# A change to a kernel

A Trainium2 kernel in Tile for eight cores. Each change is traced through the code before it is run; then its result is given, and at the end why.

## The inputs

From the reference program:

~~~python
kernel_name = 'mk_vit_tower_d1_tok_img768_r4_924ded'
~~~

The reference program's inputs, by name, type and shape, before any split over the cores:

~~~text
x: bfloat16 [8, 3, 128, 128]
L0_tok_gamma: bfloat16 [3840]
L0_tok_beta: bfloat16 [3840]
L0_tok_W: bfloat16 [3840, 192]
L0_tok_b: bfloat16 [192]
L0_attn_W_in: bfloat16 [902, 192]
L0_attn_conv_w: bfloat16 [512, 1, 4]
L0_attn_conv_b: bfloat16 [512]
L0_attn_dt_bias: bfloat16 [6]
L0_attn_A_log: bfloat16 [6]
L0_attn_D_param: bfloat16 [6]
L0_attn_norm_w: bfloat16 [384]
L0_attn_W_out: bfloat16 [192, 384]
L0_ffn_Ws: bfloat16 [192, 9]
L0_ffn_bs: bfloat16 [9]
L0_ffn_W1: bfloat16 [9, 192, 768]
L0_ffn_b1: bfloat16 [9, 768]
L0_ffn_W2: bfloat16 [9, 768, 192]
L0_ffn_b2: bfloat16 [9, 192]
~~~

## The kernel

This version passes the check below.

~~~python
from concourse import mybir, bass
import contextlib
F32 = mybir.dt.float32
BF = mybir.dt.bfloat16
U32 = mybir.dt.uint32
AF = mybir.ActivationFunctionType
OP = mybir.AluOpType
AX = mybir.AxisListType
ET = mybir.EngineType
def input_shard_spec():
    return {"x": (("core_a", "core_b", "hbm"), None, None, None)}
def bc(ap, axis, n):
    a = ap.unsqueeze(axis)
    shape = list(a.shape)
    shape[axis] = n
    return a.broadcast_to(shape)
def kernel(tc, ins, outs):
    nc = tc.nc
    ins = {k: v[tuple([slice(None)] * len(v.shape))] for k, v in ins.items()}
    x = ins["x"]
    out = outs[0][:, :, :]
    EPS = 1e-5
    es = contextlib.ExitStack()
    with es:
        cp = es.enter_context(tc.sbuf_pool(name="const", bufs=1))
        wk = es.enter_context(tc.sbuf_pool(name="work", bufs=1))
        ps = es.enter_context(tc.psum_pool(name="ps", bufs=1))
        es.enter_context(tc.manual_schedule(engines={ET.PE, ET.Activation, ET.SP, ET.DVE, ET.Pool}))
        mm, act, dve, pool, sp_q = nc.tensor.matmul, nc.scalar, nc.vector, nc.gpsimd, nc.sync
        def sb(shape, dt, name, p=wk):
            return p.tile(shape, dt, name=name)
        def zero(eng, ap2d):
            eng.memset(ap2d.bitcast(U32), 0)
        pa = ps.tile([128, 512], F32, name="pa")
        pb = ps.tile([128, 512], F32, name="pb")
        pc = ps.tile([128, 512], F32, name="pc")
        pd = ps.tile([128, 512], F32, name="pd")
        px_pool = contextlib.ExitStack()
        pxp = px_pool.enter_context(tc.psum_pool(name="pxp", bufs=1))
        pX = pxp.tile([128, 4, 2, 256], F32, name="pX")
        Xa = sb([128, 3, 3, 128], BF, "Xa")
        Xb = sb([128, 2, 3, 128], BF, "Xb")
        Wz = sb([128, 3, 192], BF, "Wz", cp)
        Wx = sb([128, 4, 192], BF, "Wx", cp)
        cwr = sb([128, 2048], BF, "cwr", cp)
        cwB = sb([128, 4, 512], BF, "cwB", cp)
        WxT0 = sb([128, 512], BF, "WxT0", cp)
        WxT1 = sb([64, 512], BF, "WxT1", cp)
        Wt = sb([128, 30, 192], BF, "Wt", cp)
        gb = sb([128, 2, 30], BF, "gb", cp)
        Wo = sb([128, 384], BF, "Wo", cp)
        Wo2 = sb([64, 384], BF, "Wo2", cp)
        w1 = sb([128, 5, 3, 768], BF, "w1", cp)
        B1 = sb([128, 384], BF, "B1", cp)
        w2 = sb([128, 9, 6, 192], BF, "w2", cp)
        Wdt = sb([6, 192], BF, "Wdt", cp)
        trow = sb([66, 192], BF, "trow", cp)
        WcT0 = sb([128, 4, 512], BF, "WcT0", cp)
        WcT1 = sb([65, 4, 512], BF, "WcT1", cp)
        WzT0 = sb([128, 384], BF, "WzT0", cp)
        WzT1 = sb([65, 384], BF, "WzT1", cp)
        WdtT0 = sb([128, 6], BF, "WdtT0", cp)
        WdtT1 = sb([65, 6], BF, "WdtT1", cp)
        Alog = sb([128, 6], BF, "Alog", cp)
        Dp = sb([128, 6], BF, "Dp", cp)
        nw = sb([128, 384], BF, "nw", cp)
        Ws = sb([64, 3, 9], BF, "Ws", cp)
        bsB = sb([128, 9], BF, "bsB", cp)
        b2 = sb([128, 192], BF, "b2", cp)
        Win = ins["L0_attn_W_in"]
        W1, W2 = ins["L0_ffn_W1"], ins["L0_ffn_W2"]
        KC = [0, 6, 12, 18, 23, 27, 30]
        def tokrows(t, width, c0, cn):
            return bass.AP(t.tensor, t.offset + c0, [[30 * width, 8], [240 * width, 16], [1, cn]])
        xh = x[0].rearrange("c h w -> h c w")
        zz = sb([128, 512], BF, "zz", cp)
        ones = sb([128, 132], BF, "ones", cp)
        zero(dve, zz[:])
        dve.memset(ones[:], 1.0)
        dve.memset(Xa[:, 1, :, 0:1], 0.0)
        dve.memset(Xa[:, 2, :, 127:128], 0.0)
        zero(dve, B1[:])
        zero(dve, b2[:])
        sp_q.dma_start(out=Xa[:, 0], in_=xh)
        act.preload_act_table_set("natural_log_exp_and_others")
        act.dma_start(out=cwr[0:128:32, :], in_=ins["L0_attn_conv_w"].rearrange("c o k -> o (c k)").broadcast_to([4, 2048]))
        for i in range(6):
            if i == 0:
                sp_q.dma_start(out=Wx[:], in_=Win[384:896, :].rearrange("(p j) m -> p j m", j=4))
            sp_q.dma_start(out=Wt[:, KC[i]:KC[i + 1], :], in_=tokrows(ins["L0_tok_W"], 192, KC[i] * 192, (KC[i + 1] - KC[i]) * 192))
        sp_q.dma_start(out=Wz[:], in_=Win[0:384, :].rearrange("(p j) m -> p j m", j=3))
        sp_q.dma_start(out=Wo[:], in_=ins["L0_attn_W_out"][0:128, :])
        sp_q.dma_start(out=Wo2[:], in_=ins["L0_attn_W_out"][128:192, :])
        for sl, e0 in enumerate([0, 2, 4, 5, 7]):
            if e0 == 4:
                for h in range(2):
                    sp_q.dma_start(out=w1[64 * h:64 * h + 64, sl, :, 384 * h:384 * h + 384], in_=W1[4, :, 384 * h:384 * h + 384].rearrange("(p c) f -> p c f", c=3))
            else:
                sp_q.dma_start(out=w1[:, sl].rearrange("p c f -> p (c f)"), in_=W1[e0:e0 + 2].rearrange("e (p c) f -> (e p) (c f)", c=3))
            if e0 == 0:
                sp_q.dma_start(out=Ws[:], in_=ins["L0_ffn_Ws"].rearrange("(p c) e -> p c e", c=3))
                for h in range(2):
                    sp_q.dma_start(out=B1[64 * h:64 * h + 18, 0:384], in_=ins["L0_ffn_b1"].rearrange("e (h f) -> (e h) f", h=2))
                sp_q.dma_start(out=b2[0:9, :], in_=ins["L0_ffn_b2"])
        for e in range(9):
            sp_q.dma_start(out=w2[:, e].rearrange("p (a i) d -> p a (i d)", i=3), in_=W2[e].rearrange("(a p i) d -> p a (i d)", a=2, i=3))
        act.dma_start(out=gb[:, 0], in_=tokrows(ins["L0_tok_gamma"], 1, 0, 30))
        act.dma_start(out=gb[:, 1], in_=tokrows(ins["L0_tok_beta"], 1, 0, 30))
        dve.memset(trow[64:66, :], 0.0)
        Xq = sb([128, 3, 128], BF, "Xq")
        def asel(o, i, pattern, base, cm, cmp, fill=0.0):
            pool.affine_select(out=o, in_=i, pattern=pattern, base=base, channel_multiplier=cm, compare_op=cmp, fill=fill)
        def warm(n, N=512, o=None):
            for _ in range(n):
                mm((pc if o is None else o)[:, 0:N], lhsT=zz[:, 0:128], rhs=zz[:, 0:N], start=True, stop=True)
        def warm128(n, o):
            warm(4 * n, 128, o)
        warm(4)
        warm(1, 256)
        def taps(k, o):
            mm(o[:], lhsT=ones[32 * k:32 * k + 1, 0:128], rhs=cwr[32 * k:32 * k + 1, k:2048:4], start=True, stop=True, tile_position=(32 * k, 0))
        identP = sb([128, 132], BF, "identP", cp)
        ident = identP[:, 2:130]
        xG = sb([128, 30, 64], BF, "xG")
        onef = sb([128, 8], F32, "onef", cp)
        mk = sb([128, 2, 8], F32, "mk", cp)
        mkb = sb([128, 2, 8], BF, "mkb", cp)
        mt = sb([128, 2, 8], F32, "mt", cp)
        own = mk[:, 1]
        pool.memset(onef[:], 1.0)
        asel(identP[:], ones[:], [[-1, 132]], 2, 1, OP.is_equal)
        for d, o in enumerate([pc, pd]):
            mm(o[:, 0:384], lhsT=identP[:, 1 + 2 * d:129 + 2 * d], rhs=Xa[:, 0].rearrange("p c w -> p (c w)"), start=True, stop=True)
        act.copy(Xb[:, 0].rearrange("p c w -> p (c w)"), pc[:, 0:384])
        asel(own, onef[:], [[-16, 8]], 0, 1, OP.is_ge)
        asel(own, own, [[16, 8]], 15, -1, OP.is_ge)
        asel(mt[:, 0], onef[:], [[-16, 8]], 1, 1, OP.is_ge)
        asel(mt[:, 0], mt[:, 0], [[16, 8]], 14, -1, OP.is_ge)
        asel(mt[:, 1], onef[:], [[-16, 8]], -1, 1, OP.is_ge)
        asel(mt[:, 1], mt[:, 1], [[16, 8]], 16, -1, OP.is_ge)
        pool.memset(xG[:].bitcast(U32)[:, :, 1:32], 0)
        pool.dma_start(out=Wdt[:], in_=Win[896:902, :])
        pool.dma_start(out=trow[65:66, :], in_=ins["L0_tok_b"].unsqueeze(0))
        pool.dma_start(out=WdtT1[64:65, :], in_=ins["L0_attn_dt_bias"].unsqueeze(0))
        pool.dma_start(out=WcT1[64:65, :, :], in_=bc(ins["L0_attn_conv_b"].unsqueeze(0), 1, 4))
        pool.dma_start(out=Alog[:], in_=ins["L0_attn_A_log"].partition_broadcast(128))
        pool.dma_start(out=nw[:], in_=ins["L0_attn_norm_w"].partition_broadcast(128))
        pool.dma_start(out=bsB[:], in_=ins["L0_ffn_bs"].partition_broadcast(128))
        pool.dma_start(out=Dp[:], in_=ins["L0_attn_D_param"].partition_broadcast(128))
        uT0 = sb([128, 67], BF, "uT0")
        uT1 = sb([65, 67], BF, "uT1")
        pool.memset(uT0[:, 0:3], 0.0)
        pool.memset(uT1[0:64, 0:3], 0.0)
        pool.memset(uT1[64:65, :], 0.25)
        zero(pool, WzT1[64:65, :])
        vT = sb([128, 3, 64], BF, "vT")
        J = sb([128, 32], BF, "J", cp)
        T = sb([128, 2, 240], BF, "T", cp)
        zero(dve, T[:].rearrange("p a m -> p (a m)"))
        onec = sb([128, 1], F32, "onec", cp)
        epst = sb([64, 1], F32, "epst", cp)
        st = sb([64, 2], BF, "st")
        xT = sb([128, 30, 64], BF, "xT")
        dve.memset(onec[:], 1.0)
        dve.memset(epst[:], EPS)
        dve.tensor_tensor(J[:], ident[:, 0:32], ident[:, 32:64], OP.add)
        dve.tensor_tensor(J[:], J[:], ident[:, 64:96], OP.add)
        dve.tensor_tensor(T[:, :, 112:128], J[:].rearrange("p (a h) -> p a h", a=2), ident[:, 96:128].rearrange("p (a h) -> p a h", a=2), OP.add)
        dve.tensor_copy(Xa[:, 1, :, 1:128], Xa[:, 0, :, 0:127])
        dve.tensor_copy(Xa[:, 2, :, 0:127], Xa[:, 0, :, 1:128])
        dve.tensor_tensor(Xq[:], Xa[:, 0], Xa[:, 0], OP.mult)
        dve.tensor_tensor(mkb[:, 1], mt[:, 0], mt[:, 1], OP.add)
        dve.tensor_copy(mkb[:, 0], own)
        dve.tensor_tensor(mk[:, 0], own, mkb[:, 1], OP.add)
        dve.tensor_copy(Xb[:, 1].rearrange("p c w -> p (c w)"), pd[:, 0:384])
        def patch(X, c0, n, a):
            ps0 = X[:].ap[0][0]
            for i in range(2):
                for c in range(4):
                    for g in range(4):
                        bb = X[32 * g:32 * g + 32, 0, 0, 0:1]
                        mov = bass.AP(bb.tensor, bb.offset + 4 * c + 2 * i, [[ps0, 32], [128, n], [1, 2], [16, 8]])
                        mm(pX[32 * c:32 * c + 32, g, a, c0 * 16:(c0 + n) * 16], lhsT=T[32 * g:32 * g + 32, a, 112 - 16 * i:144 - 16 * i], rhs=mov, start=(i == 0), stop=(i == 1), tile_position=(32 * g, 32 * c))
        pS = pX[:, 0, :, 240:256].rearrange("p d (f t) -> p d f t", f=2)
        Lk = sb([128, 2, 2, 8, 8], F32, "Lk")
        patch(Xa, 0, 9, 0)
        patch(Xa, 0, 9, 1)
        act.copy(xG[:, :, 0:2], gb[:].rearrange("p t k -> p k t"))
        pxt0 = pa[:, 0:256].bitcast(BF)
        pxt1 = pc[0:64, 0:256].bitcast(BF)
        for j in range(4):
            nc.tensor.transpose(pxt0[:, j * 128:(j + 1) * 128], Wx[:, j, 0:128], ident)
        act.copy(WxT0[:].rearrange("m (p j) -> m j p", j=4), pxt0.rearrange("m (j p) -> m j p", j=4))
        patch(Xb, 9, 6, 0)
        patch(Xb, 9, 6, 1)
        for d, src in enumerate([Xa[:, 0], Xq[:]]):
            for c in range(3):
                mm(pS[:, d].rearrange("p f t -> p (f t)"), lhsT=src[:, c, :], rhs=mkb[:].rearrange("p f t -> p (f t)"), start=(c == 0), stop=(c == 2))
        for j in range(4):
            nc.tensor.transpose(pxt1[:, j * 128:(j + 1) * 128], Wx[:, j, 128:192], ident)
        act.copy(WxT1[:].rearrange("m (p j) -> m j p", j=4), pxt1.rearrange("m (j p) -> m j p", j=4))
        taps(1, pd)
        act.copy(cwB[:, 1], pd[:])
        e2 = sb([64, 1], F32, "e2")
        nmu = sb([64, 1], F32, "nmu")
        nvar = sb([64, 1], F32, "nvar")
        lnv = sb([64, 1], F32, "lnv")
        rstd0 = sb([64, 1], F32, "rstd0")
        ev0 = sb([64, 1], F32, "ev0")
        pXv = pX[:].rearrange("p g a c -> p (g a) c")[:, :, 0:240].rearrange("p r (k b w) -> p b k r w", b=2, w=8)
        P = pa[0:64, 256:448]
        def evac(k0, k1):
            if k0 < 15 < k1:
                evac(k0, 15)
                evac(15, k1)
                return
            b = k0 // 15
            o = xT[:, k0:k1, 0:64].rearrange("p k (r w) -> p k r w", w=8)
            dve.tensor_tensor(o, pXv[:, b, k0 - b * 15:k1 - b * 15], bc(bc(gb[:, 0, k0:k1], 2, 8), 3, 8), OP.mult)
        def gm(k):
            mm(pb[64:128, 0:192], lhsT=xG[:, k, :], rhs=Wt[:, k, :], start=(k == 0), stop=(k == 29))
        def pmm(c):
            for k in range(KC[c], KC[c + 1]):
                if k + 3 < 30:
                    gm(k + 3)
                mm(P, lhsT=xT[:, k, 0:64], rhs=Wt[:, k, :], start=(k == 0), stop=False)
        pst = pd[:, 128:160].bitcast(BF)
        stT = sb([66, 64], BF, "stT")
        gbw = sb([66, 192], BF, "gbw")
        for k in range(3):
            gm(k)
        evac(0, 3)
        evac(3, KC[1])
        evac(KC[1], KC[2])
        for d in range(2):
            dve.tensor_tensor(Lk[:, d], bc(pS[:, d], 3, 8), bc(mk[:], 2, 8), OP.mult)
        evac(KC[2], KC[3])
        pool.tensor_tensor(WcT1[0:64, 1], WxT1[:], cwB[0:64, 1], OP.mult)
        pmm(0)
        pmm(1)
        for d in range(2):
            for f in range(2):
                mm(pd[0:64, d:d + 1], lhsT=Lk[:, d, f].rearrange("p a b -> p (a b)"), rhs=onec[:], start=(f == 0), stop=(f == 1))
        pmm(2)
        U = sb([128, 64], BF, "U", cp)
        Ls = sb([128, 64], BF, "Ls", cp)
        expA = sb([128, 3], F32, "expA")
        UA = sb([128, 3, 64], F32, "UA", cp)
        DI = sb([128, 3, 64], BF, "DI", cp)
        for r in range(2):
            hf = slice(r * 64, r * 64 + 64)
            asel(U[hf], ones[hf, 0:64], [[1, 64]], 0, -1, OP.is_ge)
            asel(Ls[hf], ones[hf, 0:64], [[-1, 64]], 0, 1, OP.is_gt)
        evac(KC[3], KC[4])
        evac(KC[4], KC[5])
        evac(KC[5], KC[6])
        px_pool.close()
        ps2 = es.enter_context(tc.psum_pool(name="ps2", bufs=1))
        put = ps2.tile([128, 512], F32, name="put")
        junk = ps2.tile([128, 512], F32, name="junk")
        pe_ = ps2.tile([128, 512], F32, name="pe_")
        pf_ = ps2.tile([128, 512], F32, name="pf_")
        pmm(3)
        taps(0, junk)
        taps(2, pe_)
        taps(3, pf_)
        dve.tensor_scalar(nmu[:], pd[0:64, 0:1], -1.0 / 3840, None, OP.mult)
        dve.tensor_scalar(e2[:], pd[0:64, 1:2], 1.0 / 3840, EPS, OP.mult, OP.add)
        dve.tensor_scalar(st[:, 0:1], pd[0:64, 0:1], -1.0 / 3840, None, OP.mult)
        dve.scalar_tensor_tensor(nvar[:], nmu[:], nmu[:], e2[:], OP.mult, OP.subtract)
        act.activation(lnv[:], nvar[:], AF.Ln, scale=-1.0)
        act.activation(st[:, 1:2], lnv[:], AF.Exp, scale=0.5)
        act.activation(rstd0[:], lnv[:], AF.Exp, scale=-0.5)
        dve.tensor_tensor(WcT0[:, 1], WxT0[:], cwB[:, 1], OP.mult)
        dve.tensor_copy(cwB[:, 0], junk[:])
        act.copy(cwB[:, 2], pe_[:])
        act.copy(cwB[:, 3], pf_[:])
        pool.tensor_tensor(WcT1[0:64, 0], WxT1[:], cwB[0:64, 0], OP.mult)
        pool.tensor_tensor(WcT1[0:64, 2], WxT1[:], cwB[0:64, 2], OP.mult)
        dve.tensor_scalar(ev0[:], nvar[:], -EPS, None, OP.mult)
        for r in range(2):
            hf = slice(r * 64, r * 64 + 64)
            act.activation(expA[hf], Alog[hf, r:6:2], AF.Exp)
        pool.tensor_scalar(WdtT1[64:65, :], WdtT1[64:65, :], 4.0, None, OP.mult)
        pool.tensor_scalar(expA[:], expA[:], -1.0, None, OP.mult)
        pool.tensor_tensor(UA[:], bc(expA[:], 2, 64), bc(U[:], 1, 3), OP.mult)
        pool.tensor_tensor(Wo[:], Wo[:], nw[:], OP.mult)
        pmm(4)
        nc.tensor.transpose(pst[64:66, :], st[:], ident[0:64, 0:64], tile_position=(0, 64))
        dve.tensor_copy(stT[64:66, :], pst[64:66, :])
        pmm(5)
        dve.tensor_tensor(gbw[64:66, :], pb[64:66, 0:192], trow[64:66, :], OP.add)
        dve.tensor_tensor(WcT0[:, 0], WxT0[:], cwB[:, 0], OP.mult)
        pzt0 = pd[:, 0:192].bitcast(BF)
        pzt1 = pc[0:64, 256:448].bitcast(BF)
        for j in range(3):
            nc.tensor.transpose(pzt1[:, j * 128:(j + 1) * 128], Wz[:, j, 128:192], ident[:])
        mm(P, lhsT=stT[64:66, :], rhs=gbw[64:66, :], start=False, stop=True)
        halves = [slice(0, 64), slice(64, 128)]
        bn = sb([64, 6], F32, "bn")
        mv = sb([64, 2], F32, "mv")
        l1 = sb([64, 1], F32, "l1")
        r1 = sb([64, 1], F32, "r1")
        u = sb([64, 192], BF, "u")
        dr1 = sb([64, 64], BF, "dr1")
        h0 = sb([64, 192], F32, "h0")
        dve.bn_stats(bn[:], P)
        dve.bn_aggr(mv[:], bn[:])
        for j in range(3):
            nc.tensor.transpose(pzt0[:, j * 128:(j + 1) * 128], Wz[:, j, 0:128], ident[:])
        pwd = pd[:, 256:288].bitcast(BF)
        nc.tensor.transpose(pwd[:, 0:6], Wdt[:, 0:128], ident[0:6, 0:6])
        nc.tensor.transpose(pwd[0:64, 8:14], Wdt[:, 128:192], ident[0:6, 0:6])
        warm128(3, pe_)
        act.copy(WzT1[0:64, :].rearrange("m (p j) -> m j p", j=3), pzt1.rearrange("m (j p) -> m j p", j=3))
        act.activation(l1[:], mv[:, 1:2], AF.Ln, bias=ev0[:])
        act.activation(r1[:], l1[:], AF.Exp, scale=-0.5)
        dve.tensor_scalar(u[:], P, mv[:, 0:1], None, OP.subtract)
        act.activation(h0[:], P, AF.Copy, scale=rstd0[:])
        dve.tensor_copy(WdtT0[:], pwd[:, 0:6])
        dve.tensor_copy(WdtT1[0:64, :], pwd[0:64, 8:14])
        dve.tensor_scalar(dr1[:], ident[0:64, 0:64], r1[:], None, OP.mult)
        mm(put[:, 0:64], lhsT=u[:, 0:128], rhs=dr1[:], start=True, stop=True)
        mm(junk[0:64, 64:128], lhsT=u[:, 128:192], rhs=dr1[:], start=True, stop=True)
        warm128(1, pe_)
        act.copy(uT0[:, 3:67], put[:, 0:64])
        act.copy(uT1[0:64, 3:67], junk[0:64, 64:128])
        dve.tensor_tensor(WcT0[:, 2], WxT0[:], cwB[:, 2], OP.mult)
        dve.tensor_tensor(WcT0[:, 3], WxT0[:], cwB[:, 3], OP.mult)
        dve.tensor_tensor(WcT1[0:64, 3], WxT1[:], cwB[0:64, 3], OP.mult)
        act.copy(WzT0[:].rearrange("m (p j) -> m j p", j=3), pzt0.rearrange("m (j p) -> m j p", j=3))
        U0 = uT0[:, 3:67]
        U1 = uT1[:, 3:67]
        pdt = put[:, 64:67]
        pBC = pf_[:, 0:64]
        px = pc[:, 0:192]
        pz = pb[:, 256:448]
        pseg = junk[:, 128:320]
        pG = pf_[:, 128:192]
        def pairs(o, terms, first=True, last=True):
            for i, (l, w) in enumerate(terms):
                for r in range(2):
                    mm(o[halves[r]], lhsT=l, rhs=w(r), start=(first and i == 0), stop=(last and i == len(terms) - 1))
        pairs(pdt, [(U0, lambda r: WdtT0[:, r:6:2]), (U1, lambda r: WdtT1[:, r:6:2])])
        def xw(k, wc):
            return lambda r: wc[:, k, 0:384].rearrange("p (h two c) -> p two h c", two=2, c=64)[:, r]
        for k in range(4):
            mm(pBC, lhsT=WcT0[:, k, 384:512], rhs=uT0[:, k:k + 64], start=(k == 0), stop=False)
        for k in range(4):
            mm(pBC, lhsT=WcT1[:, k, 384:512], rhs=uT1[:, k:k + 64], start=False, stop=(k == 3))
        for j in range(3):
            mm(pb[:, 256 + j * 64:320 + j * 64], lhsT=WzT0[:, j * 128:(j + 1) * 128], rhs=U0, start=True, stop=False)
            mm(pb[:, 256 + j * 64:320 + j * 64], lhsT=WzT1[:, j * 128:(j + 1) * 128], rhs=U1, start=False, stop=True)
        pairs(px, [(uT0[:, k:k + 64], xw(k, WcT0)) for k in range(4)], last=False)
        pairs(px, [(uT1[:, k:k + 64], xw(k, WcT1)) for k in range(4)], first=False)
        dta = sb([128, 3], F32, "dta")
        dte = sb([128, 3], F32, "dte")
        dtl = sb([128, 3], F32, "dtl")
        dt = sb([128, 3], F32, "dt")
        rA = sb([128, 3, 64], BF, "rA")
        Udt = sb([128, 3, 64], F32, "Udt")
        def sig(src, n, name):
            e = sb([128, n], F32, name)
            dve.tensor_scalar(e[:], src, -1.0, 60.0, OP.mult, OP.min)
            return e
        def ex(e):
            act.activation(e[:], e[:], AF.Exp)
        def ln1(e):
            act.activation(e[:], e[:], AF.Ln, bias=1.0)
        def exn(e):
            act.activation(e[:], e[:], AF.Exp, scale=-1.0)
        E = sb([128, 3, 64], BF, "E")
        WoT = sb([128, 3, 192], BF, "WoT", cp)
        BC = sb([64, 2, 64], BF, "BC")
        xs = sb([128, 3, 64], BF, "xs")
        Gu = sb([128, 3, 64], BF, "Gu")
        M = sb([128, 3, 64], BF, "M")
        sz = sb([128, 192], BF, "sz")
        act.activation(dta[:], pdt, AF.Abs)
        act.activation(dte[:], dta[:], AF.Exp, scale=-1.0)
        act.activation(dtl[:], dte[:], AF.Ln, bias=1.0)
        sBC = sig(pBC, 64, "sBC")
        szg = sig(pz, 192, "szg")
        dve.scalar_tensor_tensor(dt[:], pdt, 0.0, dtl[:], OP.max, OP.add)
        ex(sBC)
        dve.tensor_tensor(rA[:], bc(dt[:], 2, 64), UA[:], OP.mult)
        pool.tensor_tensor(Udt[:], bc(dt[:], 2, 64), bc(U[:], 1, 3), OP.mult)
        pool.tensor_tensor(Wo2[:], Wo2[:], nw[0:64, :], OP.mult)
        for r in range(2):
            hf = slice(r * 64, r * 64 + 64)
            asel(DI[hf], bc(Dp[hf, r:6:2], 2, 64), [[0, 3], [-1, 64]], 0, 1, OP.is_equal)
        m0 = sb([64, 1], F32, "m0")
        v0e = sb([64, 1], F32, "v0e")
        r0q = sb([64, 1], F32, "r0q")
        pool.tensor_tensor(m0[:], mv[:, 0:1], rstd0[:], OP.mult)
        pool.tensor_tensor(r0q[:], rstd0[:], rstd0[:], OP.mult)
        pool.tensor_tensor(v0e[:], mv[:, 1:2], r0q[:], OP.mult)
        pool.tensor_scalar(v0e[:], v0e[:], EPS, None, OP.add)
        h0c = sb([64, 192], F32, "h0c")
        pool.tensor_scalar(h0c[:], h0[:], m0[:], None, OP.subtract)
        hTs = [sb([128, 448], BF, f"hT{i}") for i in range(9)]
        for t in hTs:
            pool.memset(t[:, 384:448], 0.0)
        wT = sb([128, 64], BF, "wT")
        zero(pool, wT[:])
        I2 = sb([128, 64], BF, "I2", cp)
        for r in range(2):
            pool.tensor_copy(I2[r * 64:r * 64 + 64, :], ident[r * 64:r * 64 + 64, r * 64:r * 64 + 64])
        iota9 = sb([128, 9], F32, "iota9", cp)
        pool.iota(iota9[:], [[1, 9]], base=0, channel_multiplier=0, allow_small_or_imprecise_dtypes=True)
        warm128(1, pe_)
        for r in range(2):
            mm(pseg[halves[r]], lhsT=Ls[halves[r]], rhs=rA[halves[r]].rearrange("p h l -> p (h l)"), start=True, stop=True)
        warm(1, 256, pe_)
        ln1(sBC)
        sx = sig(px, 192, "sx")
        ex(szg)
        exn(sBC)
        ln1(szg)
        ex(sx)
        act.activation(E[:].rearrange("p h l -> p (h l)"), pseg, AF.Exp)
        ln1(sx)
        dve.tensor_tensor(BC[:, 0], sBC[0:64, :], pBC[0:64], OP.mult)
        dve.tensor_tensor(BC[:, 1], sBC[64:128, :], pBC[64:128], OP.mult)
        for r in range(2):
            mm(pG[halves[r]], lhsT=BC[:, 0], rhs=BC[:, 1], start=True, stop=True)
        pot = pd[:].bitcast(BF)
        for j in range(3):
            nc.tensor.transpose(pot[:, j * 192:j * 192 + 128], Wo[:, j * 128:(j + 1) * 128], ident[:])
        for j in range(3):
            nc.tensor.transpose(pot[:, j * 192 + 128:j * 192 + 192], Wo2[:, j * 128:(j + 1) * 128], ident[0:64, 0:64])
        warm128(2, pe_)
        exn(sx)
        exn(szg)
        act.copy(WoT[:], pot[:, 0:576].rearrange("p (j d) -> p j d", j=3))
        dve.tensor_tensor(Gu[:], bc(pG, 1, 3), Udt[:], OP.mult)
        dve.tensor_tensor(M[:], E[:], Gu[:], OP.mult)
        dve.tensor_tensor(xs[:].rearrange("p h c -> p (h c)"), sx[:], px, OP.mult)
        dve.tensor_tensor(sz[:], szg[:], pz, OP.mult)
        py = pf_[:, 256:448]
        for j in range(3):
            for i, w in enumerate([DI, M]):
                for r in range(2):
                    mm(pf_[halves[r], 256 + j * 64:320 + j * 64], lhsT=xs[halves[r], j, :], rhs=w[halves[r], j, :], start=(i == 0), stop=(i == 1))
        warm128(1, pe_)
        gT = sb([128, 3, 64], BF, "gT")
        sq = sb([128, 3, 64], BF, "sq")
        vq = sb([64, 1], F32, "vq")
        rq = sb([64, 1], F32, "rq")
        h1 = sb([64, 192], F32, "h1")
        pO = pe_[0:64, 0:192]
        pq = pb[0:64, 0:1]
        dve.tensor_tensor(gT[:].rearrange("p j t -> p (j t)"), py, sz[:], OP.mult)
        dve.tensor_tensor(sq[:], gT[:], gT[:], OP.mult)
        for j in range(3):
            mm(pO, lhsT=gT[:, j, :], rhs=WoT[:, j, :], start=(j == 0), stop=(j == 2))
        for j in range(3):
            mm(pq, lhsT=sq[:, j, :], rhs=ones[:, 0:1], start=(j == 0), stop=(j == 2))
        act.activation(vq[:], pq, AF.Ln, scale=1.0 / 384, bias=epst[:])
        phs = [pc, pd, pf_, pb, (put, junk), pa, pe_, pc, pd]
        pl = pa[:, 0:9]
        def b1mm(e, g):
            hg = halves[g]
            for i in range(3):
                o = phs[e][:, 0:384].rearrange("p (h i t) -> p i h t", h=2, i=3)[:, i]
                mm(o, lhsT=B1[hg, i:384:3], rhs=bc(ident[hg, 64 * g + 2 * e:64 * g + 2 * e + 2], 2, 64), start=(i == 0), stop=False)
        for e in [0, 1, 2]:
            b1mm(e, e % 2)
        for i in range(3):
            for h in range(2):
                mm(phs[4][h][:, h * 192 + i * 64:h * 192 + i * 64 + 64], lhsT=B1[halves[h], i:384:3], rhs=bc(ident[halves[h], 64 * h + 8 + h], 1, 64), start=(i == 0), stop=False)
        b1mm(3, 1)
        warm(5, 512, pa)
        bnO = sb([64, 6], F32, "bnO")
        mvO = sb([64, 2], F32, "mvO")
        hO = sb([64, 192], F32, "hO")
        cO = sb([64, 1], F32, "cO")
        c2 = sb([64, 1], F32, "c2")
        ve2 = sb([64, 1], F32, "ve2")
        r2 = sb([64, 1], F32, "r2")
        v = sb([64, 192], BF, "v")
        dr2 = sb([64, 64], BF, "dr2")
        Oc = sb([64, 192], F32, "Oc")
        act.activation(rq[:], vq[:], AF.Exp, scale=-0.5)
        dve.bn_stats(bnO[:], pO)
        dve.scalar_tensor_tensor(hO[:], pO, 2.0 / 192, h0c[:], OP.mult, OP.mult, accum_out=cO[:])
        dve.bn_aggr(mvO[:], bnO[:])
        dve.scalar_tensor_tensor(c2[:], mvO[:, 1:2], rq[:], cO[:], OP.mult, OP.add)
        dve.tensor_scalar(Oc[:], pO, mvO[:, 0:1], None, OP.subtract)
        act.activation(ve2[:], c2[:], AF.Ln, scale=rq[:], bias=v0e[:])
        act.activation(r2[:], ve2[:], AF.Exp, scale=-0.5)
        act.preload_act_table_set("gelu_and_others")
        dve.scalar_tensor_tensor(v[:], Oc[:], rq[:], h0c[:], OP.mult, OP.add)
        dve.tensor_scalar(dr2[:], ident[0:64, 0:64], r2[:], None, OP.mult)
        pvT0 = pe_[:, 256:320]
        pvT1 = pa[:, 256:384].rearrange("p (c t) -> p c t", c=2)
        for c in range(3):
            for r in range(2):
                mm((pvT0 if c == 0 else pvT1[:, c - 1])[halves[r]], lhsT=v[:, c:192:3], rhs=dr2[:], start=True, stop=True)
        dve.tensor_copy(vT[:, 0], pvT0)
        dve.tensor_copy(vT[:, 1:3], pvT1)
        pos = [pf_, pb, put, junk, pf_, pb, pa, pe_]
        def hid(j):
            return slice((j // 3) * 384 + j % 3, (j // 3) * 384 + 384, 3)
        def w1mm(slot, below, above, cs=range(3)):
            for c in cs:
                for (l, r) in zip(below, above):
                    for (e, j, o), h in [(l, halves[0]), (r, halves[1])]:
                        mm(o[:, j * 64:(j + 1) * 64], lhsT=w1[h, slot, c, hid(j)], rhs=vT[h, c], start=False, stop=(c == 2 and (l, r) == (below[-1], above[-1])))
        def w1pair(slot, e, cs=range(3)):
            w1mm(slot, [(e, j, phs[e]) for j in range(6)], [(e + 1, j, phs[e + 1]) for j in range(6)], cs)
        def gelu(e):
            if e == 4:
                for h in range(2):
                    act.activation(hTs[e][:, h * 192:h * 192 + 192], phs[e][h][:, h * 192:h * 192 + 192], AF.Gelu)
                return
            act.activation(hTs[e][:, 0:384], phs[e][:, 0:384], AF.Gelu)
        lg = sb([128, 9], F32, "lg")
        m8 = sb([128, 8], F32, "m8")
        hm = sb([128, 1], F32, "hm")
        ix = sb([128, 8], U32, "ix")
        th = sb([128, 9], F32, "th")
        ixf = sb([128, 1], F32, "ixf")
        den = sb([128, 9], F32, "den")
        rden = sb([128, 9], F32, "rden")
        exs = sb([128, 9], F32, "exs")
        sm = sb([128, 1], F32, "sm")
        pe = sb([128, 1], F32, "pe")
        we = sb([128, 9], F32, "we")
        ope = sb([128, 1], F32, "ope")
        web = sb([64, 9], BF, "web")
        osb = sb([64, 192], BF, "osb")
        pwT = pb[0:9, 0:32].bitcast(BF)
        pb2 = pc[0:64, 0:192]
        w1pair(0, 0, [0])
        for c in range(3):
            for r in range(2):
                mm(pl[halves[r]], lhsT=vT[0:64, c], rhs=Ws[:, c], start=(c == 0), stop=(c == 2))
        w1pair(0, 0, [1, 2])
        dve.tensor_tensor(lg[:], pl, bsB[:], OP.add)
        dve.max(m8[:], lg[:])
        dve.tensor_scalar(hm[:], m8[:, 0:1], -0.5, None, OP.mult)
        dve.max_index(ix[:], m8[:], lg[:])
        dve.scalar_tensor_tensor(h1[:], pO, rq[:], h0[:], OP.mult, OP.add)
        act.activation(th[:], lg[:], AF.Tanh, scale=0.5, bias=hm[:])
        gelu(0)
        gelu(1)
        w1pair(1, 2)
        gelu(2)
        gelu(3)
        oh = sb([128, 9], F32, "oh")
        dve.tensor_scalar(den[:], th[:], -1.0, 1.0, OP.mult, OP.add)
        dve.tensor_copy(ixf[:], ix[:, 0:1])
        dve.tensor_scalar(oh[:], iota9[:], ixf[:], None, OP.is_equal)
        dve.reciprocal(rden[:], den[:])
        dve.tensor_scalar(oh[:, 0:1], oh[:, 0:1], -1.0, None, OP.add)
        dve.scalar_tensor_tensor(exs[:], th[:], 1.0, rden[:], OP.add, OP.mult, accum_out=sm[:])
        dve.reciprocal(pe[:], sm[:])
        dve.tensor_scalar(we[:, 0:1], oh[:, 0:1], pe[:], 1.0, OP.mult, OP.add)
        dve.tensor_scalar(we[:, 1:9], oh[:, 1:9], pe[:], None, OP.mult)
        w1mm(2, [(4, j, put) for j in range(3)], [(4, j, junk) for j in range(3, 6)])
        gelu(4)
        acc2 = [sb([128, 192], F32, f"acc{i}") for i in range(2)]
        accb = [sb([128, 192], BF, f"accb{i}") for i in range(2)]
        tb = [sb([128, 192], BF, f"tb{i}") for i in range(3)]
        th8 = [sb([128, 96], BF, f"th8{i}") for i in range(2)]
        def w2mm(e):
            po = None if e == 8 else pos[e][:, 256:448]
            if e == 8:
                for i in range(2):
                    ph = [put, junk][i][:, 256:352]
                    for jj in range(3):
                        for r in range(2):
                            j = 2 * jj + r
                            mm(ph[halves[r]], lhsT=hTs[8][:, j * 64:j * 64 + 64], rhs=w2[:, 8, j, i * 96:i * 96 + 96], start=(jj == 0), stop=(jj == 2))
                    if i == 0:
                        act.activation(th8[0][:], ph, AF.Copy, scale=we[:, 8:9])
                    else:
                        dve.tensor_scalar(th8[1][:], ph, we[:, 8:9], None, OP.mult)
                return
            for jj in range(3):
                for r in range(2):
                    j = 2 * jj + r
                    mm(po[halves[r]], lhsT=hTs[e][:, j * 64:j * 64 + 64], rhs=w2[:, e, j, :], start=(jj == 0), stop=(jj == 2))
            i = e % 2
            if e in (4, 6):
                act.activation(tb[0 if e == 4 else 2][:], po, AF.Copy, scale=we[:, e:e + 1])
            elif e == 7:
                dve.tensor_scalar(tb[1][:], po, we[:, e:e + 1], None, OP.mult)
            elif e < 2:
                dve.tensor_scalar(acc2[i][:], po, we[:, e:e + 1], None, OP.mult)
            else:
                dve.scalar_tensor_tensor((accb if e in (2, 5) else acc2)[i][:], po, we[:, e:e + 1], acc2[i][:], OP.mult, OP.add)
        dve.tensor_copy(web[:], we[0:64, :])
        for slot, e in [(3, 5), (4, 7)]:
            b1mm(e, 0)
            b1mm(e + 1, 1)
            w1pair(slot, e)
            gelu(e)
            gelu(e + 1)
        nc.tensor.transpose(pwT, web[:], ident[0:64, 0:64])
        dve.tensor_copy(wT[0:9, :], pwT)
        for f in range(6):
            w2mm(f)
        def fold(t):
            mm(pb2, lhsT=I2[:], rhs=t[:], start=False, stop=False)
        mm(pb2, lhsT=wT[:], rhs=b2[:], start=True, stop=False)
        w2mm(6)
        fold(accb[0])
        w2mm(7)
        fold(tb[0])
        fold(accb[1])
        w2mm(8)
        fold(tb[2])
        fold(tb[1])
        for i in range(2):
            mm(pb2[:, i * 96:i * 96 + 96], lhsT=I2[:], rhs=th8[i][:], start=False, stop=(i == 1))
        dve.tensor_tensor(osb[:], pb2, h1[:], OP.add)
        every = sb([32, 8, 384], BF, "every")
        with tc.collective(replica_groups=[list(range(8))], shared_outs=[every[:]], sems=1) as cc:
            (recv,) = cc.sems
            inc = cc.remote_dma_broadcast_einops(every[:], osb[:], remote_sem=recv, repeat="R (p i) f -> S p R (i f)", sizes={"i": 2})
            cc.wait_inc(recv, inc, acquire=[every[:]])
        sp_q.dma_start(out=out.rearrange("b (p i) d -> p b (i d)", i=2), in_=every[:])
~~~

## The check

Each version is built for the chip and then run in the instruction-level simulator with its race detector on. The run must end, and the outputs must be finite and agree with the reference within bounds. A version can fail by a data race, a semaphore race, a deadlock, NaN or inf, wrong values, a read of memory that it has not written, or a refusal by the build. The simulator fills memory that was never written with NaN and refuses most reads of bytes that still belong to an earlier tile. Tile gives a tile its slot at its first write; tiles of one tag take their slots in the order in which the code first writes them, while other ready work may be reordered; a deadlock over slots is found when the kernel is built.

## Change 1, to the kernel above

~~~diff
--- before.py
+++ after.py
@@ -403,6 +403,8 @@
             pool.memset(t[:, 384:448], 0.0)
         wT = sb([128, 64], BF, "wT")
         zero(pool, wT[:])
+        web = sb([128, 64], BF, "web")
+        zero(pool, web[:])
         I2 = sb([128, 64], BF, "I2", cp)
         for r in range(2):
             pool.tensor_copy(I2[r * 64:r * 64 + 64, :], ident[r * 64:r * 64 + 64, r * 64:r * 64 + 64])
@@ -528,14 +530,12 @@
         pe = sb([128, 1], F32, "pe")
         we = sb([128, 9], F32, "we")
         ope = sb([128, 1], F32, "ope")
-        web = sb([64, 9], BF, "web")
         osb = sb([64, 192], BF, "osb")
-        pwT = pb[0:9, 0:32].bitcast(BF)
+        pwT = pb[0:64, 0:64]
         pb2 = pc[0:64, 0:192]
         w1pair(0, 0, [0])
         for c in range(3):
-            for r in range(2):
-                mm(pl[halves[r]], lhsT=vT[0:64, c], rhs=Ws[:, c], start=(c == 0), stop=(c == 2))
+            mm(pl, lhsT=bc(vT[0:64, c], 1, 2), rhs=Ws[:, c], start=(c == 0), stop=(c == 2))
         w1pair(0, 0, [1, 2])
         dve.tensor_tensor(lg[:], pl, bsB[:], OP.add)
         dve.max(m8[:], lg[:])
@@ -591,15 +591,15 @@
                 dve.tensor_scalar(acc2[i][:], po, we[:, e:e + 1], None, OP.mult)
             else:
                 dve.scalar_tensor_tensor((accb if e in (2, 5) else acc2)[i][:], po, we[:, e:e + 1], acc2[i][:], OP.mult, OP.add)
-        dve.tensor_copy(web[:], we[0:64, :])
+        dve.tensor_copy(web[0:64, 0:9], we[0:64, :])
         for slot, e in [(3, 5), (4, 7)]:
             b1mm(e, 0)
             b1mm(e + 1, 1)
             w1pair(slot, e)
             gelu(e)
             gelu(e + 1)
-        nc.tensor.transpose(pwT, web[:], ident[0:64, 0:64])
-        dve.tensor_copy(wT[0:9, :], pwT)
+        mm(pwT, lhsT=web[:], rhs=ident[:, 0:64], start=True, stop=True)
+        dve.tensor_copy(wT[0:64, :], pwT)
         for f in range(6):
             w2mm(f)
         def fold(t):
~~~

### Trace

1. The diff, in order.
 - `web` becomes a [128, 64] BF tile in `wk`, allocated beside `wT` and zeroed on Pool.
 - The old `web = sb([64, 9], ...)` goes.
 - `pwT` changes from `pb[0:9, 0:32].bitcast(BF)` to `pb[0:64, 0:64]`, F32.
 - The router matmuls into `pl` (`pa[:, 0:9]`) go from two per c to one, with stationary operand `bc(vT[0:64, c], 1, 2)`.
 - The DVE copy writes `web[0:64, 0:9]`.
 - The PE transpose becomes a matmul of `web` against `ident[:, 0:64]`, and the copy out fills `wT[0:64, :]`.

2. New tile `web`. `zero(pool, web[:])` bitcasts [128, 64] BF to [128, 32] U32, the form already used for `wT`, which has the same shape. All 128 × 64 elements get 0. Then `dve.tensor_copy(web[0:64, 0:9], we[0:64, :])` writes nine columns on the lower half. Are any bytes unwritten when the matmul reads the whole tile? Columns 9..63 and partitions 64..127 hold zero from Pool; columns 0..8 of partitions 0..63 hold `we`. Nothing is NaN.

3. Who orders the Pool memset, the DVE write and the PE read? These are accesses to one tracked tile from three engines, outside any critical section, so the waits are generated. Can the added DVE wait on Pool close a cycle? The memset stands in Pool's stream directly after `zero(pool, wT[:])` and before `I2` and `iota9`. Earlier Pool work waits on `dt`, `mv`, `rstd0` and `h0`, all produced by DVE and ACT long before `we`. DVE also already needs `iota9`, a later Pool instruction, for `oh`, which feeds `we`. So by the time DVE reaches the copy, Pool is past the memset. No cycle.

4. Space. A partition's share of `web` grows from 18 to 128 bytes. The large tiles are `w1` 23040, `w2` 20736, `Wt` 11520, four of 4096 (`cwr`, `cwB`, `WcT0`, `WcT1`), nine `hT` at 896 and `every` 6144; these come to about 86 KB, and the rest are of a few KB or less. The growth is trivial.

5. Router matmul, shapes. `vT[0:64, c]` is [64, 64]; `unsqueeze(1)` gives [64, 1, 64] and the broadcast [64, 2, 64], with steps 0 and 1 in the free dims. That is 128 stationary columns, K = 64. `rhs=Ws[:, c]` is [64, 9] and `pl` is [128, 9]. Output row m = 64r + t takes column t of `vT`, so both halves get the logits that the two old matmuls gave. c = 0 starts, c = 1 adds, c = 2 stops.

6. Is a stationary operand with a repeated dim legal? The partition dim is untouched and steps one row; the Trainium skill says an operand is a start address plus step/count pairs, with every later dim an element step within the partition. A zero step is a read here, so repetition names no destination twice. The kernel uses `bc(...)` on moving operands in `b1mm` and strided stationary operands such as `B1[hg, i:384:3]`, but has no three-dim `lhsT`. The skill does describe a three-dim weight pattern for DoubleRow, and for fast weight load asks for 128 columns and a column step between -1,023 and 1,024. Neither 0 nor 1 leaves that range. Whether the builder accepts this exact form is not shown in the printed lines; nothing in them forbids it.

7. Bank `pa` under the wider start. `start` at c = 0 clears bits in all four quadrants with one matmul, where formerly each half cleared two. Is a group open in `pa`? `pvT1` at columns 256:384 finished with its single start/stop matmuls, and `vT[:, 1:3]` was copied from it before this matmul could read `vT`. Expert 5 uses `pa` only later, from `b1mm(5, 0)` on. The surrounding `w1pair(0, 0, ...)` writes `pc` and `pd`. The previous `pa` writers used K = 64 at row 0 (`pvT1`) and K = 128 (`warm`); between them and the router stands the DVE copy of `vT`, so no row-tile overlap opens.

8. `lg` reads all of `pl`, 128 partitions × 9 columns, all written by the three matmuls. That closes the router.

9. Weight transpose. `ident = identP[:, 2:130]` with the select on `2 + p - j == 0`, so `ident[p, q]` is 1 exactly at q = p. The matmul has K = 128, M = 64, N = 64: out[m, n] = Σ_k web[k, m]·ident[k, n] = web[n, m]. For m = 0..8 that is `we[n, m]` in bf16, multiplied by 1 and exact in F32; for m = 9..63 it is 0. Partitions k ≥ 64 meet zero in both operands. Operands are both BF at partition 0, and the output is F32 in one bank: legal without transpose mode.

10. Does `pb[0:64, 0:64]` collide? `pb` carried expert 3 in columns 0:384, read by `gelu(3)` on ACT. The new matmul overlaps that read, so it waits for it, as a write after a read on one tile. `start=True` clears bits in quadrants 0 and 1; no group is open in `pb` then, since experts 5 to 8 live in `pa`, `pe_`, `pc`, `pd`. The next user is `w2mm(1)` at `pb[:, 256:448]`, issued after it on PE; same-bank accesses of PE and DVE within a tensor are serialized, and the copy of `pwT` precedes the `w2mm` arithmetic on DVE. Clearing bits leaves data intact anyway.

11. `dve.tensor_copy(wT[0:64, :], pwT)` reads one PSUM input, [64, 64] F32, into [64, 64] BF. Rows 0..8 are the weights, 9..63 rewritten zeros, 64..127 still zero from Pool. Do extra rows disturb `mm(pb2, lhsT=wT[:], rhs=b2[:], start=True, ...)`? `b2` is zeroed on DVE and only `b2[0:9, :]` is loaded, so their products are 0. The result is unchanged.

12. Forecast. Shapes, initial bytes, bank use and values all close. The riskiest new access is the zero-step three-dim stationary operand in `mm(pl, lhsT=bc(vT[0:64, c], 1, 2), ...)`; its 2 × 64 columns match `pl`'s 128 partitions and its partition dim steps one row. A refusal there is the leading way to fail; a pass is expected.

Verdict before the run: it passes the check (chance of passing: 84 in 100).

### Result

The version was refused by the build.

~~~text
AssertionError: matmul: the stationary operand (lhsT) lowers to [[192, 64], [0, 2], [1, 64]], which must be a [K, M] pattern with exactly one free dimension (got 3 dims including the partition dim); slice or rearrange lhsT so its free dims merge (the compiler back end: "RHS AP can only have one free dimension")
~~~

## Trying a fix

The build refuses `mm(pl, lhsT=bc(vT[0:64, c], 1, 2), ...)`, the line the change put in place of the two matmuls per c. In the printed pattern, [192, 64] is the partition dim: 64 partitions, with a `vT` row of 3 × 64 = 192 elements. [0, 2] is the broadcast and [1, 64] the tokens. Steps 0 and 1 do not merge into one run, so the stationary operand keeps two free dims where one is allowed. The moving operands in `b1mm` may be broadcast; the rule names `lhsT`. The repair has to supply 128 real columns under one step. Restoring the pair of matmuls would also build, but would undo the merge. A tile `vR` that holds each token row twice keeps one matmul per c. No other printed `lhsT` has two free dims.

~~~diff
--- before.py
+++ after.py
@@ -502,4 +502,6 @@
         dve.tensor_copy(vT[:, 0], pvT0)
         dve.tensor_copy(vT[:, 1:3], pvT1)
+        vR = sb([64, 3, 128], BF, "vR")
+        dve.tensor_copy(vR[:].rearrange("p c (r t) -> p c r t", r=2), bc(vT[0:64], 2, 2))
         pos = [pf_, pb, put, junk, pf_, pb, pa, pe_]
         def hid(j):
@@ -536,5 +538,5 @@
         w1pair(0, 0, [0])
         for c in range(3):
-            mm(pl, lhsT=bc(vT[0:64, c], 1, 2), rhs=Ws[:, c], start=(c == 0), stop=(c == 2))
+            mm(pl, lhsT=vR[:, c], rhs=Ws[:, c], start=(c == 0), stop=(c == 2))
         w1pair(0, 0, [1, 2])
         dve.tensor_tensor(lg[:], pl, bsB[:], OP.add)
~~~

`vR[:, c]` is [64, 128] with one free dim of step 1, and column 64r + t holds token t, so `pl` gets the same logits in both halves. The DVE copy follows both writes of `vT`, and the generated waits order it before the matmuls. It adds 768 bytes per partition. The copy reads a zero-step source of three free dims, as many as in `evac`. The weight-transpose matmul has not yet been built, and is the remaining risk. Chance of passing: 88 in 100.

The patched version passed the check.

The pass confirms that `vR[:, c]` is a legal stationary operand with matching values, and that the weight-transpose matmul builds within this version, though no run tested it alone; the patched version was not run on a chip. The patch cures the fault for the check and keeps one router matmul per c. It costs a tile of 768 bytes per partition and a DVE copy on which those matmuls now wait.

## Why change 1 failed

The deciding rule is the builder's: a stationary operand is a [K, M] pattern whose dims after the partition merge into one. A repeat ahead of the 64 columns would merge only with an outer step of 64, which means a second stored copy, as `vR` has. Before the change the lines were safe because `lhsT=vT[0:64, c]` had the columns alone, and the loop over r wrote the second half.

On a chip. The build refuses this version, so no program exists and nothing reaches a chip.

The trace in hindsight. Step 6 went wrong. It posed the right question of `bc(vT[0:64, c], 1, 2)`, then closed it with "nothing in them forbids it". Its support was borrowed: the three-dim DoubleRow weight pattern belongs to an explicit `perf_mode`, and the column-step range decides fast weight load, not whether an ordinary `lhsT` is legal. Step 6 itself noted that the kernel has "no three-dim `lhsT`". In the passing code every stationary operand, `B1[hg, i:384:3]` and `w1[h, slot, c, hid(j)]` included, has one free dimension, while among matmul operands broadcasts stand only in `rhs`. That contrast was a hint, and testing whether the steps merge would have sharpened it.

Step 7 reached a true conclusion for a loose reason: in the changed kernel the router matmul for c = 0 reads only `vT[:, 0]`, which is copied from `pe_`. What holds it behind the copy out of `pvT1` is that both touch the bank of `pa`, where Tile serializes accesses of two engines. In the patched version the copy into `vR` reads `vT[0:64]` for all three c, so the data orders it as well. Step 12 named the true place as the leading risk, but its forecast of a pass rested on step 6.

To carry over. When a change puts a broadcast or reshaped view into a matmul's `lhsT`, write out its step/count pairs and check that the free dims merge into one; a step-0 repeat ahead of the columns does not, though `rhs` takes a step-0 broadcast with two free dims in `b1mm`.
